# A change to a kernel

A Trainium2 kernel in raw Bass. Each change is traced through the code before it is run; then its result is given, and at the end why.

## The inputs

From the reference program:

~~~python
kernel_name = 'mk_conv_seq_d1_conv_nchw512_a78a9c'
_drawn_inputs = setup_inputs
def setup_inputs(seed: int = 0):
    np.random.seed(seed)
    _w = jnp.asarray
    def _rec_inputs():
        import jax
        import jax.numpy as jnp
        _gk = jax.random.key(seed)
        x = -0.000125 + 0.9999 * jax.random.normal(jax.random.fold_in(_gk, 1), (4, 512, 128, 128), jnp.float32)
        return x
    x = _rec_inputs()
    def _L0_conv_setup():
        import jax, jax.numpy as jnp
        import numpy as np
        B, C, H, W = (4, 512, 128, 128)
        CQ = C // 8
        key = jax.random.key(seed)
        ks = jax.random.split(key, 8)
        s = 0.05
        return {'x': jax.random.normal(ks[0], (B, C, H, W), jnp.float32), 'Wq': jax.random.normal(ks[1], (CQ, C), jnp.float32) * s, 'bq': jax.random.normal(ks[2], (CQ,), jnp.float32) * s, 'Wk': jax.random.normal(ks[3], (CQ, C), jnp.float32) * s, 'bk': jax.random.normal(ks[4], (CQ,), jnp.float32) * s, 'Wv': jax.random.normal(ks[5], (C, C), jnp.float32) * s, 'bv': jax.random.normal(ks[6], (C,), jnp.float32) * s, 'gamma': jax.random.uniform(ks[7], (1,), jnp.float32)}
    _L0_conv_all = _L0_conv_setup()
    _L0_conv_in = {k: v for k, v in _L0_conv_all.items() if k in ('Wq', 'bq', 'Wk', 'bk', 'Wv', 'bv', 'gamma', )}
    del _L0_conv_all
    return {
        "x": x,
        "L0_conv_Wq": _L0_conv_in["Wq"],
        "L0_conv_bq": _L0_conv_in["bq"],
        "L0_conv_Wk": _L0_conv_in["Wk"],
        "L0_conv_bk": _L0_conv_in["bk"],
        "L0_conv_Wv": _L0_conv_in["Wv"],
        "L0_conv_bv": _L0_conv_in["bv"],
        "L0_conv_gamma": _L0_conv_in["gamma"],
    }
def setup_inputs(seed=0):
    import zlib
    import numpy as np
    out = dict(_drawn_inputs(seed))
    spreads = {}
    factors = {}
    for name, (base, spread) in spreads.items():
        noise = np.random.default_rng([zlib.crc32(name.encode()), seed]).standard_normal(out[name].shape)
        drawn = base * np.exp(spread * noise) if base else spread * noise
        out[name] = jnp.asarray(drawn.astype(out[name].dtype))
    for name, factor in factors.items():
        out[name] = (out[name] * factor).astype(out[name].dtype)
    return out
~~~

## The kernel

This version passes the check below. Parts that the changes do not touch are left out, as marked.

~~~python
from contextlib import ExitStack
import concourse.bass as bass
from concourse import mybir
F32 = mybir.dt.float32
F32R = mybir.dt.float32r
BF16 = mybir.dt.bfloat16
ALU = mybir.AluOpType
ACT = mybir.ActivationFunctionType
AX_X = mybir.AxisListType.X
P = 128
B, C, H, W = 4, 512, 128, 128
CQ = C // 8
CK = C // P
LINES = 4
NG = H // LINES
TILE = LINES * C
GP = LINES * P
PAD = 1024
RROWS = 4
RCOLS = 2
MASK = -(2.0 ** 127)
CR_CHUNK = 4
CR_QK = 2
CR_ONE = 1
CR_Z = 8
CR_T = 2
CR_ZW = 2
CR_Y = 4
CR_ST = 16
def criss_cross(nc, x_rows, x_cols, w_qk, w_v, b_qk, b_v, gamma, scratch, out):
    ctx = ExitStack()
    with ctx:
# ... lines 33 to 36 left out
        def sem(name):
            return ctx.enter_context(nc.semaphore(name))
        def f32(ap):
            return ap.bitcast(F32)
        def lines(ap):
            return ap.rearrange("p (r n) -> p r n", r=LINES)
        tiles = sb("tiles", [P, 4, TILE])
        x_hi = sb("x_hi", [P, CK, GP], F32R)
        x_lo = sb("x_lo", [P, CK, GP], F32R)
        qk = sb("qk", [P, H * W])
# ... lines 47 to 55 left out
        xc_hi = sb("xc_hi", [P, 2, C], F32R)
        xc_lo = sb("xc_lo", [P, 2, C], F32R)
        xb = sb("xb", [P, CR_Y, C])
        joined = sb("joined", [P, 2, C])
        ost = sb("ost", [P, 2, TILE])
        wqk_hi = sb("wqk_hi", [P, CK, P], F32R)
        wqk_lo = sb("wqk_lo", [P, CK, P], F32R)
# ... lines 63 to 67 left out
        ident = sb("ident", [P, P])
        ident_b = sb("ident_b", [P, P], BF16)
        mask_b = sb("mask_b", [P, GP], BF16)
        row_max = sb("row_max", [P, H])
        row_sum = sb("row_sum", [P, H])
        row_max_t = sb("row_max_t", [P, W])
        row_sum_t = sb("row_sum_t", [P, W])
        col_max = sb("col_max", [P, LINES])
        both_max = sb("both_max", [P, LINES])
        row_shift = sb("row_shift", [P, LINES])
        row_fac = sb("row_fac", [P, 2, LINES])
# ... lines 79 to 83 left out
        ps_y = [pb(f"ps_y{i}", [P, 512]) for i in range(2)]
        ps_t = [pb(f"ps_t{i}", [P, 512]) for i in range(2)]
        ps_z = [pb(f"ps_z{i}", [P, 512]) for i in range(2)]
        ps_e = pb("ps_e", [P, GP])
        ps_p = pb("ps_p", [P, GP])
        w_in = sem("w_in")
# ... lines 90 to 95 stand in the diff
        xh_ok = sem("xh_ok")
        xh2_ok = sem("xh2_ok")
        xl_ok = sem("xl_ok")
        qk_mm = sem("qk_mm")
        qk_kept = sem("qk_kept")
        qk_split_hi = sem("qk_split_hi")
        qk_split = sem("qk_split")
        e_mm = sem("e_mm")
        max_ok = sem("max_ok")
        shift_ok = sem("shift_ok")
        exp_ok = sem("exp_ok")
        sum_ok = sem("sum_ok")
        p_mm = sem("p_mm")
        pth_ok = sem("pth_ok")
        ptl_ok = sem("ptl_ok")
        t_mm = sem("t_mm")
        th_ok = sem("th_ok")
        tl_ok = sem("tl_ok")
        z_mm = sem("z_mm")
        zw_ok = sem("zw_ok")
        stat_mm = sem("stat_mm")
        stat_ok = sem("stat_ok")
        small = sem("small")
        rfac_ok = sem("rfac_ok")
        xch_ok = sem("xch_ok")
        xcl_ok = sem("xcl_ok")
        xb_ok = sem("xb_ok")
        joined_ok = sem("joined_ok")
        y_mm = sem("y_mm")
        y_ok = sem("y_ok")
        SMALL = 6
        block = ctx.enter_context(nc.Block())
        class Group:
# ... lines 129 to 138 left out
            def after(self, k):
                ring = RCOLS if self.cols else RROWS
                return Group(self.b, self.t, self.slot + k, self.cols) if self.slot + k < ring else \
                    Group(self.b, self.t + (self.slot + k) // ring, (self.slot + k) % ring, self.cols)
            def line(self, r):
                return self.n * LINES + r
            def all_line(self, r):
                return self.q * LINES + r
        def loop_groups(eng, b, cols, body):
            ring = RCOLS if cols else RROWS
            turns = NG // ring
            with eng.Fori(0, turns - 1) as t:
                for j in range(ring):
# ... lines 152 to 161 stand in the diff
            sp.dma_start(ost[:, 1, 0:CK * P], w_qk).then_inc(w_in, 16)
            sp.dma_start(bqk[:, :], b_qk).then_inc(w_in, 16)
            sp.dma_start(gam[:, :], gamma.to_broadcast([P, 1])).then_inc(w_in, 16)
            sp.dma_start(gbv[:, :], b_v.to_broadcast([P, C])).then_inc(w_in, 16)
            for s in range(2):
                sp.sem_inc(stored[s], CR_ST)
            def load_rows(g):
# ... lines 169 to 208 stand in the diff
        @block.gpsimd
        def _(pool):
            nc.gpsimd.memset(ident[:, :], 0.0).then_inc(ident_ok, 1)
            nc.gpsimd.memset(ident_b[:, :], 0.0).then_inc(ident_ok, 1)
            nc.gpsimd.memset(mask_b[:, :], 0.0).then_inc(ident_ok, 1)
            pool.wait_ge(ident_ok, 3)
            for m in (ident, ident_b):
                nc.gpsimd.affine_select(out=m[:, :], in_=m[:, :], compare_op=ALU.not_equal, fill=1.0,
                                        base=0, pattern=[[-1, P]], channel_multiplier=1).then_inc(ident_ok, 1)
            nc.gpsimd.affine_select(out=lines(mask_b[:, :]), in_=lines(mask_b[:, :]), compare_op=ALU.not_equal,
# ... lines 219 to 248 stand in the diff
            act.sem_inc(qk_kept, CR_QK)
            act.sem_inc(exp_ok, CR_ONE)
            act.sem_inc(zw_ok, CR_ZW)
            act.wait_ge(w_in, 5 * 16)
            def x_high(g, ck):
                if ck == 2:
                    return
                if ck == 0:
                    act.wait_ge(x_in[g.slot], g.loads * 16)
                act.wait_ge(qk_mm, g.n * CK + ck + 1 - CR_CHUNK + CR_CHUNK)
                nc.scalar.activation(x_hi[:, ck, :], tiles[:, g.slot, ck * GP:(ck + 1) * GP],
                                     ACT.Copy).then_inc(xh_ok, 1)
            def keep_qk(g):
                act.wait_ge(qk_mm, (g.n + 1) * CK + CR_CHUNK)
                nc.scalar.activation(qk[:, bass.ds(g.g * GP, GP)], ps_y[g.s][:, :], ACT.Identity,
                                     bias=bqk[:, 0:1]).then_inc(qk_kept, 1)
            def t_high(g, r):
                act.wait_ge(t_mm, g.all_line(r + 1))
                nc.scalar.activation(t_hi[:, r % 2, :], ps_t[r % 2][:, :], ACT.Copy).then_inc(th_ok, 1)
            def exps(g):
                act.wait_ge(shift_ok, g.q + 1 + CR_ONE)
                act.wait_ge(p_mm, g.q + CR_ONE)
                nc.scalar.activation(probs[:, :], shifted[:, :], ACT.Exp).then_inc(exp_ok, 1)
            def pt_high(g):
# ... lines 273 to 278 stand in the diff
                        act.wait_ge(stored[g.s], g.pair * 16 + CR_ST)
# ... lines 280 to 308 stand in the diff
                        if r < 2:
# ... lines 310 to 332 stand in the diff
                    for r in range(LINES):
                        if r == 0:
                            xc_high(g, 3)
                        elif left >= 1:
                            xc_high(g.after(1), r - 1)
                        if r < 3:
                            t_high(g, r + 1)
                        elif left >= 1:
                            t_high(g.after(1), 0)
                        if r == 0 and left >= 1:
                            exps(g.after(1))
# ... lines 344 to 350 stand in the diff
            dve.sem_inc(shift_ok, CR_ONE)
            dve.sem_inc(ptl_ok, CR_ONE)
            dve.sem_inc(tl_ok, CR_T)
            dve.sem_inc(y_ok, CR_Y)
            dve.wait_ge(w_in, 5 * 16)
            w_v_in = ost[:, 0, :].rearrange("p (k n) -> p k n", k=CK)
            w_qk_in = ost[:, 1, 0:CK * P].rearrange("p (k n) -> p k n", k=CK)
            nc.vector.tensor_copy(wv_hi[:, :, :], w_v_in).then_inc(wsplit, 1)
            nc.vector.tensor_copy(wqk_hi[:, :, :], w_qk_in).then_inc(wsplit, 1)
# ... lines 360 to 362 left out
            nc.vector.tensor_tensor(wv_lo[:, :, :], w_v_in, f32(wv_hi[:, :, :]), ALU.subtract).then_inc(wsplit, 1)
            nc.vector.tensor_tensor(wqk_lo[:, :, :], w_qk_in, f32(wqk_hi[:, :, :]), ALU.subtract).then_inc(wsplit, 1)
# ... lines 365 to 370 left out
            def split_high(g):
                if not g.cols:
                    dve.wait_ge(qk_kept, g.n + 1 + CR_QK)
                dve.wait_ge(e_mm, g.q + CR_ONE)
                q, k = qk_lines(g)
                nc.vector.tensor_copy(lines(q2[0:CQ, :]), q).then_inc(qk_split_hi, 1)
                nc.vector.tensor_copy(lines(k_hi2[CQ:P, :]), k).then_inc(qk_split_hi, 1)
                nc.vector.tensor_copy(lines(k_hi2[0:CQ, :]), k).then_inc(qk_split_hi, 1)
            def split_low(g):
                dve.wait_ge(qk_split_hi, 3 * g.q + 3)
                q, k = qk_lines(g)
                nc.vector.tensor_tensor(lines(q2[CQ:P, :]), q, lines(f32(q2[0:CQ, :])), ALU.subtract).then_inc(qk_split, 1)
                nc.vector.tensor_tensor(lines(k_lo0[0:CQ, :]), k, lines(f32(k_hi2[CQ:P, :])), ALU.subtract).then_inc(qk_split, 1)
            def spread(ap):
                return ap.unsqueeze(2).to_broadcast([P, LINES, P])
            def top_energy(g):
                dve.wait_ge(e_mm, g.q + 1 + CR_ONE)
                top = col_max[:, :] if g.cols else row_max[:, bass.ds(g.g * LINES, LINES)]
                nc.vector.reduce_max(top, lines(ps_e[:, :]), AX_X).then_inc(max_ok, 1)
            def joint_top(g):
                dve.wait_ge(max_ok, g.q + 1)
                nc.vector.tensor_tensor(both_max[:, :], col_max[:, :],
                                        row_max_t[:, bass.ds(g.g * LINES, LINES)], ALU.max).then_inc(small, 1)
            def shift(g):
                if g.cols:
                    dve.wait_ge(small, g.n * SMALL + 1)
                    top = both_max[:, :]
                else:
                    dve.wait_ge(max_ok, g.q + 1)
                    top = row_max[:, bass.ds(g.g * LINES, LINES)]
                dve.wait_ge(exp_ok, g.q + CR_ONE)
                nc.vector.tensor_tensor(lines(shifted[:, :]), lines(ps_e[:, :]), spread(top),
                                        ALU.subtract).then_inc(shift_ok, 1)
            def row_below(g):
                nc.vector.tensor_tensor(row_shift[:, :], row_max_t[:, bass.ds(g.g * LINES, LINES)],
                                        both_max[:, :], ALU.subtract).then_inc(small, 1)
            def total(g):
                dve.wait_ge(exp_ok, g.q + 1 + CR_ONE)
                sums = sum_a[:, :] if g.cols else row_sum[:, bass.ds(g.g * LINES, LINES)]
                nc.vector.reduce_sum(sums, lines(probs[:, :]), AX_X).then_inc(sum_ok, 1)
            def row_total(g):
                dve.wait_ge(rfac_ok, g.n + 1)
                nc.vector.tensor_tensor(sum_b[:, :], row_sum_t[:, bass.ds(g.g * LINES, LINES)],
                                        row_fac[:, g.s, :], ALU.mult).then_inc(small, 1)
            def both_totals(g):
                dve.wait_ge(sum_ok, g.q + 1)
                dve.wait_ge(small, g.n * SMALL + 3)
                nc.vector.tensor_tensor(sum_c[:, :], sum_a[:, :], sum_b[:, :], ALU.add).then_inc(small, 1)
            def inverse(g):
                dve.wait_ge(small, g.n * SMALL + 4)
                nc.vector.reciprocal(sum_r[:, :], sum_c[:, :]).then_inc(small, 1)
            def scales(g):
                dve.wait_ge(small, g.n * SMALL + 5)
                nc.vector.tensor_scalar(scale[:, g.s, :], sum_r[:, :], gam[:, 0:1], None, ALU.mult).then_inc(small, 1)
            def pt_low(g):
                dve.wait_ge(pth_ok, g.q + 1)
                nc.vector.tensor_tensor(pt_lo[:, g.s, :], ps_p[:, :], f32(pt_hi[:, g.s, :]),
                                        ALU.subtract).then_inc(ptl_ok, 1)
            def t_low(g, r):
# ... lines 430 to 480 stand in the diff
                    if r == 0:
                        dve.wait_ge(stored[g.s], g.pair * 16 + CR_ST)
                        dve.wait_ge(small, g.n * SMALL + SMALL)
                    dve.wait_ge(xb_ok, g.line(r + 1))
                    dve.wait_ge(y_mm, g.line(r + 1))
# ... lines 486 to 513 stand in the diff
                        if r == 0 and not last:
                            top_energy(g.after(1))
                        if r < 2:
                            join(g, r + 2)
                        elif not last:
                            join(g.after(1), r - 2)
                        if r == 0 and not last:
                            joint_top(g.after(1))
# ... lines 522 to 533 left out
                        if r == 1 and not last:
                            pt_low(g.after(1))
                            total(g.after(1))
                            row_total(g.after(1))
                        if r == 2 and not last:
                            inverse(g.after(1))
                        if r == 2 and left >= 2:
# ... lines 541 to 548 stand in the diff
            pe.sem_inc(qk_mm, CR_CHUNK)
            pe.sem_inc(e_mm, CR_ONE)
            pe.sem_inc(p_mm, CR_ONE)
            pe.sem_inc(z_mm, CR_Z)
            pe.wait_ge(ident_ok, 6)
            pe.wait_ge(wsplit, 6)
            def energies(g):
                pe.wait_ge(qk_split, 2 * g.q + 2)
                pe.wait_ge(shift_ok, g.q + CR_ONE)
                if g.cols:
                    nc.tensor.matmul(ps_e[:, :], ident_b[:, :], mask_b[:, :], start=True, stop=False)
                for r in range(LINES):
                    l = slice(r * P, (r + 1) * P)
                    nc.tensor.matmul(ps_e[:, l], q2[:, l], k_hi2[:, l], start=not g.cols, stop=False)
                    last = nc.tensor.matmul(ps_e[:, l], q2[:, l], k_lo0[:, l], start=False,
                                            stop=not g.cols or r == LINES - 1)
                last.then_inc(e_mm, 1)
            def transpose_probs(g):
                pe.wait_ge(exp_ok, g.q + 1 + CR_ONE)
                pe.wait_ge(ptl_ok, g.q + CR_ONE)
                for r in range(LINES):
                    l = slice(r * P, (r + 1) * P)
                    last = nc.tensor.transpose(ps_p[:, l], probs[:, l], ident[:, :])
                last.then_inc(p_mm, 1)
            def transpose_line(g, r, src):
                pe.wait_ge(tl_ok, g.all_line(r) - 1 + CR_T)
                for ck in range(CK):
                    last = nc.tensor.transpose(ps_t[r % 2][:, ck * P:(ck + 1) * P], src(ck), ident[:, :])
                last.then_inc(t_mm, 1)
            def sums(g, r, hi, lo):
                if r == 0:
                    pe.wait_ge(ptl_ok, g.q + 1 + CR_ONE)
                l = slice(r * P, (r + 1) * P)
                bank, s = ps_z[r % 2][:, :], r % 2
# ... lines 583 to 620 stand in the diff
                        elif left >= 1:
                            transpose_x(g.after(1), r - 2)
                        if r < 2 and left >= 2:
# ... lines 624 to 637 stand in the diff
                def transpose_joined(g, r):
                    pe.wait_ge(joined_ok, g.line(r + 1))
                    transpose_line(g, r, lambda ck: joined[:, r % 2, ck * P:(ck + 1) * P])
                def project_v(g, r):
                    pe.wait_ge(tl_ok, g.all_line(r + 1) + CR_T)
                    pe.wait_ge(y_ok, g.line(r) - 1 + CR_Y)
                    bank, s = ps_y[r % 2][:, :], r % 2
                    for ck in range(CK):
                        l = slice(ck * P, (ck + 1) * P)
                        nc.tensor.matmul(bank, t_hi[:, s, l], wv_hi[:, ck, :], start=ck == 0, stop=False)
                        nc.tensor.matmul(bank, t_hi[:, s, l], wv_lo[:, ck, :], start=False, stop=False)
# ... lines 649 to 659 stand in the diff
                def group(g, left):
                    for r in range(LINES):
                        if r == 0 and left >= 1:
                            energies(g.after(1))
                        if r < 2:
                            column_sums(g, r + 2)
                        elif left >= 1:
                            column_sums(g.after(1), r - 2)
                        if r < 3:
                            transpose_joined(g, r + 1)
                        elif left >= 1:
# ... lines 671 to 678 stand in the diff
    import numpy as np
    from concourse.bass_utils import run_bass_kernel_spmd
    x = np.asarray(inputs["x"])
    wq, wk, wv = (np.asarray(inputs[f"L0_conv_W{n}"]) for n in "qkv")
    bq, bk, bv = (np.asarray(inputs[f"L0_conv_b{n}"]) for n in "qkv")
    arrays = {
        "x_rows": x.reshape(B, CK, P, NG, GP).transpose(0, 3, 2, 1, 4).reshape(B * NG, P, TILE),
# ... lines 686 to 695 left out
    scratch = nc.dram_tensor("row_sums", (B, H, W * C + PAD), F32, kind="Internal").ap()
# ... lines 697 to 700 left out
~~~

## The check

Each version is built for the chip and then run in the instruction-level simulator with its race detector on. The run must end, and the outputs must be finite and agree with the reference within bounds. A version can fail by a data race, a semaphore race, a deadlock, NaN or inf, wrong values, a read of memory that it has not written, or a refusal by the build. The simulator fills memory that was never written with NaN and refuses most reads of bytes that still belong to an earlier tile.

## Change 1, to the kernel above

~~~diff
--- before.py
+++ after.py
@@ -90,6 +90,8 @@
         x_in = [sem(f"x_in{i}") for i in range(4)]
         xc_in = [sem(f"xc_in{i}") for i in range(2)]
         zw_in = [sem(f"zw_in{i}") for i in range(2)]
+        zw0_in = sem("zw0_in")
+        tail_stored = sem("tail_stored")
         stored = [sem(f"stored{i}") for i in range(2)]
         ident_ok = sem("ident_ok")
         wsplit = sem("wsplit")
@@ -152,10 +154,14 @@
                     body(Group(b, t, j, cols), NG)
             for j in range(ring):
                 body(Group(b, turns - 1, j, cols), ring - 1 - j)
+        def follows(g, left, k):
+            return g.after(k) if left >= k else Group(g.b, 0, k - left - 1, True)
         def loop_images(eng, rows, cols):
-            with eng.Fori(0, B) as b:
+            with eng.Fori(0, B - 1) as b:
                 rows(b)
-                cols(b)
+                cols(b, True)
+            rows(B - 1)
+            cols(B - 1, False)
         @block.sync
         def _(sp):
             sp.dma_start(ost[:, 0, :], w_v).then_inc(w_in, 16)
@@ -169,40 +175,56 @@
                 sp.dma_start(tiles[:, g.slot, :], x_rows[bass.ds(g.n, 1), :, :]
                              .rearrange("a p n -> p (a n)")).then_inc(x_in[g.slot], 16)
             def load_cols(g):
-                sp.dma_start(tiles[:, g.s, :], x_cols[bass.ds(g.n, 1), :, :]
+                sp.dma_start(tiles[:, 2 * g.s, :], x_cols[bass.ds(g.n, 1), :, :]
                              .rearrange("a p n -> p (a n)")).then_inc(xc_in[g.s], 16)
-            def load_sums(g):
-                sp.dma_start(tiles[:, 2 + g.s, :], scratch[bass.ds(g.b, 1), :, bass.ds(g.g * TILE, TILE)]
-                             .rearrange("a p n -> p (a n)")).then_inc(zw_in[g.s], 16)
+            def load_sums(g, first, past, arrived):
+                sp.dma_start(tiles[:, 2 * g.s + 1, first * C:past * C],
+                             scratch[bass.ds(g.b, 1), :, bass.ds(PAD + g.g * TILE + first * C, (past - first) * C)]
+                             .rearrange("a p n -> p (a n)")).then_inc(arrived, 16)
+            def store_sums(g, first, past, landed):
+                sp.wait_ge(zw_ok, g.line(past) + CR_ZW)
+                sp.dma_start(scratch[bass.ds(g.b, 1), bass.ds(g.g * LINES + first, past - first), PAD:PAD + W * C]
+                             .rearrange("a h (w c) -> w (a h) c", c=C),
+                             lines(ost[:, g.s, :])[:, first:past, :]).then_inc(landed, 16)
             def rows(b):
-                for j in range(RROWS):
-                    load_rows(Group(b, 0, j))
                 def group(g, left):
                     if left >= RROWS:
                         sp.wait_ge(t_mm, g.all_line(LINES))
                         load_rows(g.after(RROWS))
-                    sp.wait_ge(zw_ok, g.line(LINES) + CR_ZW)
-                    sp.dma_start(scratch[bass.ds(b, 1), bass.ds(g.g * LINES, LINES), 0:W * C]
-                                 .rearrange("a h (w c) -> w (a h) c", c=C),
-                                 lines(ost[:, g.s, :])).then_inc(stored[g.s], 16)
+                    elif g.s == 0:
+                        sp.wait_ge(t_mm, g.all_line(LINES))
+                        load_cols(Group(b, 0, g.slot // 2, True))
+                    if left > 0:
+                        store_sums(g, 0, LINES, stored[g.s])
+                    else:
+                        store_sums(g, 0, LINES - 1, tail_stored)
+                        store_sums(g, LINES - 1, LINES, stored[g.s])
                 loop_groups(sp, b, False, group)
-            def cols(b):
-                load_cols(Group(b, 0, 0, True))
-                for s in range(2):
-                    sp.wait_ge(stored[s], (b * NG + NG // 2) * 16 + CR_ST)
-                load_cols(Group(b, 0, 1, True))
-                for s in range(2):
-                    load_sums(Group(b, 0, s, True))
-                def group(g, left):
-                    if left >= RCOLS:
+            def cols(b, more):
+                sp.wait_ge(stored[0], (b * NG + NG // 2) * 16 + CR_ST)
+                sp.wait_ge(stored[1], (b * NG + NG // 2) * 16 + CR_ST)
+                sp.wait_ge(tail_stored, b * 16 + 16)
+                load_sums(Group(b, 0, 0, True), 0, 1, zw0_in)
+                load_sums(Group(b, 0, 0, True), 1, LINES, zw_in[0])
+                load_sums(Group(b, 0, 1, True), 0, LINES, zw_in[1])
+                def group(g, left):
+                    if left >= RCOLS or more:
                         sp.wait_ge(xb_ok, g.line(LINES))
-                        load_cols(g.after(RCOLS))
+                        if left >= RCOLS:
+                            load_cols(g.after(RCOLS))
+                        else:
+                            load_rows(Group(b + 1, 0, 2 * g.s))
                         sp.wait_ge(joined_ok, g.line(LINES))
-                        load_sums(g.after(RCOLS))
+                        if left >= RCOLS:
+                            load_sums(g.after(RCOLS), 0, LINES, zw_in[g.s])
+                        else:
+                            load_rows(Group(b + 1, 0, 2 * g.s + 1))
                     sp.wait_ge(y_ok, g.line(LINES) + CR_Y)
                     sp.dma_start(out[bass.ds(g.n, 1), :, :].rearrange("a p n -> p (a n)"),
                                  ost[:, g.s, :]).then_inc(stored[g.s], 16)
                 loop_groups(sp, b, True, group)
+            for j in range(RROWS):
+                load_rows(Group(0, 0, j))
             loop_images(sp, rows, cols)
             for s in range(2):
                 sp.wait_ge(stored[s], B * NG * 16 + CR_ST)
@@ -219,30 +241,34 @@
                                     fill=MASK, base=0, pattern=[[0, LINES], [-1, P]],
                                     channel_multiplier=1).then_inc(ident_ok, 1)
             pool.wait_ge(wsplit, 6)
+            def x_low(g, ck):
+                if ck == 2:
+                    pool.wait_ge(xh2_ok, g.n + 1)
+                else:
+                    pool.wait_ge(xh_ok, g.n * (CK - 1) + (3 if ck == 3 else ck + 1))
+                nc.gpsimd.tensor_tensor(x_lo[:, ck, :], tiles[:, g.slot, ck * GP:(ck + 1) * GP],
+                                        f32(x_hi[:, ck, :]), ALU.subtract).then_inc(xl_ok, 1)
             def rows(b):
-                def group(g):
-                    for ck in range(CK):
-                        if ck == 2:
-                            pool.wait_ge(xh2_ok, g.n + 1)
-                        else:
-                            pool.wait_ge(xh_ok, g.n * (CK - 1) + (3 if ck == 3 else ck + 1))
-                        nc.gpsimd.tensor_tensor(x_lo[:, ck, :], tiles[:, g.slot, ck * GP:(ck + 1) * GP],
-                                                f32(x_hi[:, ck, :]), ALU.subtract).then_inc(xl_ok, 1)
-                with pool.Fori(0, NG // RROWS) as t:
-                    for j in range(RROWS):
-                        group(Group(b, t, j))
-            def cols(b):
-                def group(g):
+                def group(g, left):
+                    if left >= 1:
+                        for ck in range(CK):
+                            x_low(g.after(1), ck)
+                loop_groups(pool, b, False, group)
+            def cols(b, more):
+                def group(g, left):
                     for r in range(LINES):
-                        x_line = tiles[:, g.s, r * C:(r + 1) * C]
+                        x_line = tiles[:, 2 * g.s, r * C:(r + 1) * C]
                         pool.wait_ge(xch_ok, g.line(r + 1))
                         nc.gpsimd.tensor_tensor(xc_lo[:, r % 2, :], x_line, f32(xc_hi[:, r % 2, :]),
                                                 ALU.subtract).then_inc(xcl_ok, 1)
                         pool.wait_ge(y_ok, g.line(r + 1) - CR_Y + CR_Y)
                         nc.gpsimd.tensor_tensor(xb[:, r, :], x_line, gbv[:, :], ALU.add).then_inc(xb_ok, 1)
-                with pool.Fori(0, NG // RCOLS) as t:
-                    for j in range(RCOLS):
-                        group(Group(b, t, j, True))
+                    if left == 0 and more:
+                        for ck in range(CK):
+                            x_low(Group(b + 1, 0, 0), ck)
+                loop_groups(pool, b, True, group)
+            for ck in range(CK):
+                x_low(Group(0, 0, 0), ck)
             loop_images(pool, rows, cols)
         @block.scalar
         def _(act):
@@ -273,6 +299,39 @@
                 act.wait_ge(p_mm, g.q + 1 + CR_ONE)
                 act.wait_ge(z_mm, g.all_line(0) - LINES + CR_Z)
                 nc.scalar.activation(pt_hi[:, g.s, :], ps_p[:, :], ACT.Copy).then_inc(pth_ok, 1)
+            def xc_high(g, r, first=False):
+                if r == 0:
+                    act.wait_ge(xc_in[g.s], g.loads * 16)
+                if not first:
+                    act.wait_ge(z_mm, g.all_line(r) - 1 + CR_Z)
+                nc.scalar.activation(xc_hi[:, r % 2, :], tiles[:, 2 * g.s, r * C:(r + 1) * C],
+                                     ACT.Copy).then_inc(xch_ok, 1)
+            def row_factor(g):
+                act.wait_ge(small, g.n * SMALL + 2)
+                nc.scalar.activation(row_fac[:, g.s, :], row_shift[:, :], ACT.Exp).then_inc(rfac_ok, 1)
+            def rows_lead(b, step):
+                g0, g1, g2 = (Group(b, 0, j) for j in range(3))
+                if step == 0:
+                    x_high(g0, 0)
+                if step == 1:
+                    x_high(g0, 1)
+                if step == 2:
+                    x_high(g0, 3)
+                if step == 4:
+                    x_high(g1, 0)
+                    x_high(g1, 1)
+                    keep_qk(g0)
+                if step == 5:
+                    t_high(g0, 0)
+                    x_high(g1, 3)
+                    exps(g0)
+                if step == 6:
+                    t_high(g0, 1)
+                    x_high(g2, 0)
+                    pt_high(g0)
+                    x_high(g2, 1)
+                    keep_qk(g1)
+                    x_high(g2, 3)
             def rows(b):
                 def keep_sums(g, r):
                     if r == 0:
@@ -280,29 +339,16 @@
                     act.wait_ge(z_mm, g.all_line(r + 1) + CR_Z)
                     nc.scalar.activation(ost[:, g.s, r * C:(r + 1) * C], ps_z[r % 2][:, :],
                                          ACT.Copy).then_inc(zw_ok, 1)
-                g0, g1, g2 = (Group(b, 0, j) for j in range(3))
-                for ck in range(CK):
-                    x_high(g0, ck)
-                x_high(g1, 0)
-                x_high(g1, 1)
-                keep_qk(g0)
-                t_high(g0, 0)
-                t_high(g0, 1)
-                x_high(g1, 3)
-                x_high(g2, 0)
-                x_high(g2, 1)
-                keep_qk(g1)
-                exps(g0)
-                pt_high(g0)
-                x_high(g2, 3)
                 def group(g, left):
                     for r in range(LINES):
                         if r == 2 and left >= 2:
                             keep_qk(g.after(2))
-                        if r == 2 and left >= 1:
-                            exps(g.after(1))
-                        if r == 3 and left >= 1:
-                            pt_high(g.after(1))
+                        if r == 2:
+                            exps(follows(g, left, 1))
+                            if left == 0:
+                                row_factor(follows(g, left, 1))
+                        if r == 3:
+                            pt_high(follows(g, left, 1))
                         if left >= 3:
                             x_high(g.after(3), r)
                         keep_sums(g, r)
@@ -310,23 +356,12 @@
                             t_high(g, r + 2)
                         elif left >= 1:
                             t_high(g.after(1), r - 2)
+                        if r < 2 and left == 0:
+                            xc_high(follows(g, left, 1), r, True)
+                rows_lead(b, 6)
                 loop_groups(act, b, False, group)
-            def cols(b):
-                def xc_high(g, r):
-                    if r == 0:
-                        act.wait_ge(xc_in[g.s], g.loads * 16)
-                    act.wait_ge(z_mm, g.all_line(r) - 1 + CR_Z)
-                    nc.scalar.activation(xc_hi[:, r % 2, :], tiles[:, g.s, r * C:(r + 1) * C],
-                                         ACT.Copy).then_inc(xch_ok, 1)
-                def row_factor(g):
-                    act.wait_ge(small, g.n * SMALL + 2)
-                    nc.scalar.activation(row_fac[:, g.s, :], row_shift[:, :], ACT.Exp).then_inc(rfac_ok, 1)
+            def cols(b, more):
                 g0 = Group(b, 0, 0, True)
-                xc_high(g0, 0)
-                xc_high(g0, 1)
-                exps(g0)
-                row_factor(g0)
-                pt_high(g0)
                 xc_high(g0, 2)
                 t_high(g0, 0)
                 def group(g, left):
@@ -344,7 +379,11 @@
                             row_factor(g.after(1))
                         if r == 1 and left >= 1:
                             pt_high(g.after(1))
+                        if more and r >= 2 * left:
+                            rows_lead(b + 1, r + 2 - left * LINES)
                 loop_groups(act, b, True, group)
+            for step in range(6):
+                rows_lead(0, step)
             loop_images(act, rows, cols)
         @block.vector
         def _(dve):
@@ -430,51 +469,67 @@
                 dve.wait_ge(th_ok, g.all_line(r + 1))
                 nc.vector.tensor_tensor(t_lo[:, r % 2, :], ps_t[r % 2][:, :], f32(t_hi[:, r % 2, :]),
                                         ALU.subtract).then_inc(tl_ok, 1)
+            def x_high(g):
+                dve.wait_ge(x_in[g.slot], g.loads * 16)
+                dve.wait_ge(qk_mm, g.n * CK + 3 - CR_CHUNK + CR_CHUNK)
+                nc.vector.tensor_copy(x_hi[:, 2, :], tiles[:, g.slot, 2 * GP:3 * GP]).then_inc(xh2_ok, 1)
+            def rows_lead(b, step):
+                g0, g1, g2 = (Group(b, 0, j) for j in range(3))
+                if step == 2:
+                    x_high(g0)
+                if step == 4:
+                    split_high(g0)
+                    split_low(g0)
+                if step == 5:
+                    x_high(g1)
+                    t_low(g0, 0)
+                    top_energy(g0)
+                    shift(g0)
+                if step == 6:
+                    t_low(g0, 1)
+                    total(g0)
+                    pt_low(g0)
+                    split_high(g1)
+                    x_high(g2)
+                    split_low(g1)
             def rows(b):
-                def x_high(g):
-                    dve.wait_ge(x_in[g.slot], g.loads * 16)
-                    dve.wait_ge(qk_mm, g.n * CK + 3 - CR_CHUNK + CR_CHUNK)
-                    nc.vector.tensor_copy(x_hi[:, 2, :], tiles[:, g.slot, 2 * GP:3 * GP]).then_inc(xh2_ok, 1)
-                g0, g1, g2 = (Group(b, 0, j) for j in range(3))
-                x_high(g0)
-                x_high(g1)
-                split_high(g0)
-                split_low(g0)
-                t_low(g0, 0)
-                t_low(g0, 1)
-                x_high(g2)
-                top_energy(g0)
-                shift(g0)
-                split_high(g1)
-                total(g0)
-                pt_low(g0)
-                split_low(g1)
                 def group(g, left):
                     for r in range(LINES):
-                        if r == 1 and left >= 1:
-                            top_energy(g.after(1))
-                            shift(g.after(1))
+                        if r == 1:
+                            if left == 0:
+                                dve.wait_ge(stat_mm, b + 1)
+                                nc.vector.tensor_copy(row_max_t[:, :], ps_y[0][:, 0:P]).then_inc(stat_ok, 1)
+                                nc.vector.tensor_copy(row_sum_t[:, :], ps_y[0][:, P:2 * P]).then_inc(stat_ok, 1)
+                            top_energy(follows(g, left, 1))
+                            if left == 0:
+                                dve.wait_ge(stat_ok, 2 * b + 2)
+                                joint_top(follows(g, left, 1))
+                            shift(follows(g, left, 1))
+                            if left == 0:
+                                row_below(follows(g, left, 1))
                         if r == 1 and left >= 3:
                             x_high(g.after(3))
-                        if r == 3 and left >= 1:
-                            pt_low(g.after(1))
-                        if r == 2 and left >= 2:
-                            split_high(g.after(2))
-                        if r == 2 and left >= 1:
-                            total(g.after(1))
+                        if r == 3:
+                            pt_low(follows(g, left, 1))
+                        if r == 2:
+                            split_high(follows(g, left, 2))
+                            total(follows(g, left, 1))
                         if r < 2:
                             t_low(g, r + 2)
                         elif left >= 1:
                             t_low(g.after(1), r - 2)
-                        if r == 3 and left >= 2:
-                            split_low(g.after(2))
+                        if r == 3:
+                            split_low(follows(g, left, 2))
+                rows_lead(b, 6)
                 loop_groups(dve, b, False, group)
-            def cols(b):
-                def join(g, r):
-                    if r == 0:
+            def cols(b, more):
+                def join(g, r, first=0):
+                    if first and r == 0:
+                        dve.wait_ge(zw0_in, b * 16 + 16)
+                    elif r == first:
                         dve.wait_ge(zw_in[g.s], g.loads * 16)
                     dve.wait_ge(z_mm, g.all_line(r + 1) + CR_Z)
-                    nc.vector.scalar_tensor_tensor(out=joined[:, r % 2, :], in0=tiles[:, 2 + g.s, r * C:(r + 1) * C],
+                    nc.vector.scalar_tensor_tensor(out=joined[:, r % 2, :], in0=tiles[:, 2 * g.s + 1, r * C:(r + 1) * C],
                                                    scalar=row_fac[:, g.s, r:r + 1], in1=ps_z[r % 2][:, :],
                                                    op0=ALU.mult, op1=ALU.add).then_inc(joined_ok, 1)
                 def output(g, r):
@@ -486,28 +541,14 @@
                     nc.vector.scalar_tensor_tensor(out=ost[:, g.s, r * C:(r + 1) * C], in0=ps_y[r % 2][:, :],
                                                    scalar=scale[:, g.s, r:r + 1], in1=xb[:, r, :],
                                                    op0=ALU.mult, op1=ALU.add).then_inc(y_ok, 1)
-                g0, g1 = Group(b, 0, 0, True), Group(b, 0, 1, True)
-                split_high(g0)
-                split_low(g0)
-                dve.wait_ge(stat_mm, b + 1)
-                nc.vector.tensor_copy(row_max_t[:, :], ps_y[0][:, 0:P]).then_inc(stat_ok, 1)
-                nc.vector.tensor_copy(row_sum_t[:, :], ps_y[0][:, P:2 * P]).then_inc(stat_ok, 1)
-                dve.wait_ge(stat_ok, 2 * b + 2)
-                top_energy(g0)
-                joint_top(g0)
-                shift(g0)
-                row_below(g0)
-                split_high(g1)
-                pt_low(g0)
-                total(g0)
+                g0 = Group(b, 0, 0, True)
                 row_total(g0)
-                join(g0, 0)
                 both_totals(g0)
-                join(g0, 1)
                 inverse(g0)
+                scales(g0)
+                join(g0, 0, 1)
+                join(g0, 1, 1)
                 t_low(g0, 0)
-                scales(g0)
-                split_low(g1)
                 def group(g, left):
                     for r in range(LINES):
                         last = left < 1
@@ -541,8 +582,12 @@
                             split_high(g.after(2))
                         if r == 3 and left >= 2:
                             split_low(g.after(2))
+                        if more and r >= 2 * left:
+                            rows_lead(b + 1, r + 2 - left * LINES)
                         output(g, r)
                 loop_groups(dve, b, True, group)
+            for step in range(6):
+                rows_lead(0, step)
             loop_images(dve, rows, cols)
         @block.tensor
         def _(pe):
@@ -583,38 +628,55 @@
                 nc.tensor.matmul(bank, pt_hi[:, g.s, l], hi[:, s, :], start=True, stop=False)
                 nc.tensor.matmul(bank, pt_lo[:, g.s, l], hi[:, s, :], start=False, stop=False)
                 nc.tensor.matmul(bank, pt_hi[:, g.s, l], lo[:, s, :], start=False, stop=True).then_inc(z_mm, 1)
+            def project_qk(g, ck, first=0):
+                if ck == 0:
+                    if first == 1:
+                        pe.wait_ge(ptl_ok, g.q + CR_ONE)
+                    elif first:
+                        pe.wait_ge(y_ok, g.b * W - (first == 2) + CR_Y)
+                    else:
+                        pe.wait_ge(qk_kept, g.n - 1 + CR_QK)
+                pe.wait_ge(xl_ok, g.n * CK + ck + 1)
+                bank = (ps_p if first == 1 else ps_y[1 - g.s])[:, :]
+                nc.tensor.matmul(bank, wqk_hi[:, ck, :], x_hi[:, ck, :], start=ck == 0, stop=False)
+                nc.tensor.matmul(bank, wqk_lo[:, ck, :], x_hi[:, ck, :], start=False, stop=False)
+                nc.tensor.matmul(bank, wqk_hi[:, ck, :], x_lo[:, ck, :], start=False,
+                                 stop=ck == CK - 1).then_inc(qk_mm, 1)
+            def transpose_x(g, r):
+                transpose_line(g, r, lambda ck: tiles[:, g.slot, ck * GP + r * P:ck * GP + (r + 1) * P])
+            def rows_lead(b, step):
+                g0, g1, g2 = (Group(b, 0, j) for j in range(3))
+                if step == 3:
+                    project_qk(g0, 0, 1)
+                    project_qk(g0, 1, 1)
+                if step == 4:
+                    project_qk(g0, 2, 1)
+                    project_qk(g0, 3, 1)
+                if step == 5:
+                    transpose_x(g0, 0)
+                    energies(g0)
+                if step == 6:
+                    transpose_x(g0, 1)
+                    project_qk(g1, 0, 2)
+                    project_qk(g1, 1, 2)
+                    transpose_probs(g0)
+                    project_qk(g1, 2, 2)
+                    project_qk(g1, 3, 2)
+                    project_qk(g2, 0, 3)
+                    project_qk(g2, 1, 3)
             def rows(b):
-                def project_qk(g, ck):
-                    if ck == 0:
-                        pe.wait_ge(qk_kept, g.n - 1 + CR_QK)
-                    pe.wait_ge(xl_ok, g.n * CK + ck + 1)
-                    bank = ps_y[g.s][:, :]
-                    nc.tensor.matmul(bank, wqk_hi[:, ck, :], x_hi[:, ck, :], start=ck == 0, stop=False)
-                    nc.tensor.matmul(bank, wqk_lo[:, ck, :], x_hi[:, ck, :], start=False, stop=False)
-                    nc.tensor.matmul(bank, wqk_hi[:, ck, :], x_lo[:, ck, :], start=False,
-                                     stop=ck == CK - 1).then_inc(qk_mm, 1)
-                def transpose_x(g, r):
-                    transpose_line(g, r, lambda ck: tiles[:, g.slot, ck * GP + r * P:ck * GP + (r + 1) * P])
                 def row_sums(g, r):
                     pe.wait_ge(tl_ok, g.all_line(r + 1) + CR_T)
                     pe.wait_ge(zw_ok, g.line(r) - 1 + CR_ZW)
                     sums(g, r, t_hi, t_lo)
-                g0, g1, g2 = (Group(b, 0, j) for j in range(3))
-                pe.wait_ge(y_ok, b * W + CR_Y)
-                for ck in range(CK):
-                    project_qk(g0, ck)
-                transpose_x(g0, 0)
-                transpose_x(g0, 1)
-                for ck in range(CK):
-                    project_qk(g1, ck)
-                energies(g0)
-                project_qk(g2, 0)
-                project_qk(g2, 1)
-                transpose_probs(g0)
                 def group(g, left):
                     for r in range(LINES):
-                        if r == 1 and left >= 1:
-                            energies(g.after(1))
+                        if r == 1:
+                            if left == 0:
+                                pe.wait_ge(sum_ok, b * 2 * NG + NG)
+                                nc.tensor.transpose(ps_y[0][:, 0:P], row_max[:, :], ident[:, :])
+                                nc.tensor.transpose(ps_y[0][:, P:2 * P], row_sum[:, :], ident[:, :]).then_inc(stat_mm, 1)
+                            energies(follows(g, left, 1))
                         row_sums(g, r)
                         if r < 2:
                             transpose_x(g, r + 2)
@@ -624,14 +686,15 @@
                             project_qk(g.after(2), r + 2)
                         elif r >= 2 and left >= 3:
                             project_qk(g.after(3), r - 2)
-                        if r == 2 and left >= 1:
-                            transpose_probs(g.after(1))
+                        if r == 2:
+                            transpose_probs(follows(g, left, 1))
+                rows_lead(b, 6)
                 loop_groups(pe, b, False, group)
-            def cols(b):
+            def cols(b, more):
                 def column_sums(g, r, first=False):
                     pe.wait_ge(xcl_ok, g.line(r + 1))
                     if first:
-                        pe.wait_ge(zw_ok, (b + 1) * H + CR_ZW)
+                        pe.wait_ge(zw_ok, b * H + H - 1 + r + CR_ZW)
                     else:
                         pe.wait_ge(joined_ok, g.line(r) - 1)
                     sums(g, r, xc_hi, xc_lo)
@@ -649,11 +712,6 @@
                         last = nc.tensor.matmul(bank, t_lo[:, s, l], wv_hi[:, ck, :], start=False, stop=ck == CK - 1)
                     last.then_inc(y_mm, 1)
                 g0 = Group(b, 0, 0, True)
-                energies(g0)
-                pe.wait_ge(sum_ok, b * 2 * NG + NG)
-                nc.tensor.transpose(ps_y[0][:, 0:P], row_max[:, :], ident[:, :])
-                nc.tensor.transpose(ps_y[0][:, P:2 * P], row_sum[:, :], ident[:, :]).then_inc(stat_mm, 1)
-                transpose_probs(g0)
                 column_sums(g0, 0, True)
                 column_sums(g0, 1, True)
                 transpose_joined(g0, 0)
@@ -671,8 +729,12 @@
                             transpose_joined(g.after(1), 0)
                         if r == 1 and left >= 1:
                             transpose_probs(g.after(1))
+                        if more and r >= 2 * left:
+                            rows_lead(b + 1, r + 2 - left * LINES)
                         project_v(g, r)
                 loop_groups(pe, b, True, group)
+            for step in range(6):
+                rows_lead(0, step)
             loop_images(pe, rows, cols)
 def kernel(**inputs):
     import concourse.bacc as bacc
~~~

### Trace

1. The diff in order.
 - Semaphores: `zw0_in` and `tail_stored` are added.
 - Control: `follows` is added. `loop_images` peels the last image and passes `more` to `cols`.
 - sync: column tiles move to slots 0 and 2, row sums to slots 1 and 3. Scratch columns shift by `PAD`. The last row store is split. The next image's row loads move into the end of `cols`.
 - gpsimd: `x_low` becomes a function running one group ahead.
 - scalar: `xc_high` and `row_factor` are hoisted, `rows_lead` is added, `keep_sums` stays in `rows`.
 - vector: `x_high` is hoisted, `rows_lead` is added, the `row_max_t` and `row_sum_t` copies move into the last row group, and `join` gets `first`.
 - tensor: `project_qk` is hoisted and its banks change to `ps_p` or `ps_y[1 - g.s]`; the statistics transposes move; `column_sums` has a new first wait.

2. Scratch bounds. The store covers `PAD:PAD + W * C`, and the row length is `W * C + PAD`. The last load starts at 1024 + 31*2048 and is 2048 long, so it ends at 1024 + 65536, exactly the row length. In bounds, and both sides use the same offset.

3. Does anything overwrite `ost[:, 1, :]` while the first three lines of row group 31 are still being stored? The output loop waits only `stored[g.s]`, and that part counts on `tail_stored`. However, sync runs `sp.wait_ge(tail_stored, b * 16 + 16)` before it issues the `zw0_in` load, and vector waits `dve.wait_ge(zw0_in, b * 16 + 16)` in `join(g0, 0, 1)` before any column output. The chain is ordered. All 16 of a DMA's increments are awaited, as the Trainium skill's DMA page requires.

4. Slot reuse. Row groups 28 to 31 hold slots 0 to 3. Slots 0 and 2 are refilled by `load_cols` after `t_mm` reaches the whole group. Slots 1 and 3 are refilled after the stores of group 31, whose `zw_ok` follows every transpose. Both are closed by those waits.

5. First image, head of the pipeline. Initial counts: `qk_mm` 4, `qk_kept` 2, `ptl_ok` 1, `y_ok` 4. Scalar steps 0 to 2 write `x_hi` chunks 0, 1, 3. Vector step 2 writes chunk 2, its wait being `qk_mm >= 3`, already met. gpsimd issues `x_low` for chunks 0 to 3 of group 0 ahead of the image loop. Nothing blocks here.

6. Tensor step 3 calls `project_qk(g0, 0, 1)`. With `first == 1` the wait is `ptl_ok >= 1`, already met. The destination is `bank = (ps_p if first == 1 else ps_y[1 - g.s])[:, :]`, so all four chunks of group 0 accumulate in `ps_p`. `qk_mm` rises from 4 to 8.

7. Who reads that projection? Scalar step 4 runs `x_high(g1, 0)` at `qk_mm >= 5`, `x_high(g1, 1)` at 6, then `keep_qk(g0)`. Its text is printed in the starting kernel and no hunk covers it: the scalar hunk ends just after `act.wait_ge(w_in, 5 * 16)` and the next begins inside `pt_high`. It waits `qk_mm >= (0 + 1) * 4 + 4 = 8` and reads `ps_y[g.s][:, :]`. The old `project_qk` wrote `ps_y[g.s]`, so `keep_qk` used to match it. The new producer does not write that bank.

8. Has anything written `ps_y[0]` by then? Tensor steps 0 to 4 write only `ps_p`. Step 5 writes `ps_t[0]` and `ps_e`. The first tensor write into `ps_y[0]` is `project_qk(g1, 0, 2)` in step 6, bank `ps_y[1 - 1]`. It comes after `energies(g0)`, which waits `qk_split >= 2`. Vector's `split_high(g0)` precedes that and waits `qk_kept >= 3`, thus the completion of `keep_qk(g0)`. So `keep_qk(g0)` is certain to read `ps_y[0]` before any write to it. `stat_mm` and `project_v` write `ps_y[0]` far later. The printed lines hold no other writer; the left-out lines before the engine programs cannot be judged, but none was needed for this bank before the change.

9. Consequence: the 512 columns of unwritten PSUM go through `ACT.Identity` into `qk`, and the simulator's fill there is NaN. The values then pass to `q2`, the energies and the softmax.

10. Later groups. `project_qk(g1)` writes `ps_y[0]` while `keep_qk(g1)` reads `ps_y[1]`. `project_qk(g2, 0, 3)` writes `ps_y[1 - 0] = ps_y[1]`, waiting only on `y_ok >= 4` and `xl_ok >= 9`. Chunk 0 of group 2 needs `x_high(g2, 0)`, which scalar issues before `keep_qk(g1)`. So scalar's read of `ps_y[1]` and tensor's write of it have no order: a bank conflict, which the Trainium skill's PSUM page describes as an error. In the steady part, group 3 writes `ps_y[0]` after `qk_kept >= 4`, i.e. two groups kept, while `keep_qk` of group 2 reads `ps_y[0]`. Same defect, repeated.

11. Remaining places, briefly. `transpose_probs(g0)` reuses `ps_p` after the `exp_ok` wait, whose chain passes through `keep_qk(g0)`, so it is ordered. `column_sums(g0, r, True)` waits `zw_ok >= b*128 + 127 + r + 2`; for r = 0 that is row line 126 kept, the last user of `ps_z[0]`, and for r = 1 line 127. Right counts. `xc_high(..., r, True)` skips the `z_mm` wait, and its buffer's previous readers belong to the previous image's columns, which are ordered before this image's `z_mm`. The first `join` is split between `zw0_in` and `zw_in[0]`, each once per image, so the counts stay aligned.

12. Weighing. The earliest fault, certain on every schedule, is `keep_qk(g0)` reading the never-written `ps_y[0]` while the projection sits in `ps_p`. NaN in `qk` is its symptom, and the unordered pair on `ps_y[1]` follows a little later. The forecast is failure by a read of unwritten PSUM, with NaN or a race report as the nearest alternatives.

Verdict before the run: it reads memory that it has not written, or goes out of bounds (chance of passing: 4 in 100).

### Result

The version read memory that it had not written, or went out of bounds.

~~~text
RuntimeError: Attempt to read data for psum tensor ps_y0 (id: 1) accessed memory that's uninitialized
~~~

## Trying a fix

Steps 7 and 8 found this fault: the uninitialized `ps_y0` is `ps_y[0]`, read by `keep_qk(g0)`. Step 10 found the same slip in later groups. A repair must make `keep_qk` follow both bank choices of `project_qk`, whose waits already fit them.

~~~diff
--- before.py
+++ after.py
@@ -285,7 +285,8 @@
                 nc.scalar.activation(x_hi[:, ck, :], tiles[:, g.slot, ck * GP:(ck + 1) * GP],
                                      ACT.Copy).then_inc(xh_ok, 1)
-            def keep_qk(g):
+            def keep_qk(g, first=False):
                 act.wait_ge(qk_mm, (g.n + 1) * CK + CR_CHUNK)
-                nc.scalar.activation(qk[:, bass.ds(g.g * GP, GP)], ps_y[g.s][:, :], ACT.Identity,
+                bank = (ps_p if first else ps_y[1 - g.s])[:, :]
+                nc.scalar.activation(qk[:, bass.ds(g.g * GP, GP)], bank, ACT.Identity,
                                      bias=bqk[:, 0:1]).then_inc(qk_kept, 1)
             def t_high(g, r):
@@ -321,5 +322,5 @@
                     x_high(g1, 0)
                     x_high(g1, 1)
-                    keep_qk(g0)
+                    keep_qk(g0, True)
                 if step == 5:
                     t_high(g0, 0)
~~~

Group 0 is now read from `ps_p`, which `transpose_probs(g0)` rewrites only after a chain through `keep_qk(g0)`. Later groups are read from the bank written, and `qk_kept >= g.n + 1` covers the keep of two groups before. No semaphore count changes. The main risk is a race or deadlock at an image boundary that the early stop hid; the printed waits there appear consistent. Chance of passing: 82 in 100.

The patched version passed the check.

The run confirms the bank pairing and shows no second fault at the image boundaries. The patch adds no wait, keeps the change's early first group and cures the fault; the patched version was not run on a chip. The two bank choices were not tested apart. The definition of `g.s` is among the left-out lines; that it alternates 0 and 1 from group to group is inferred from its uses. The forecast's `qk_kept >= g.n + 1` holds from group 3 on; groups 1 and 2 wait on `y_ok` instead.

## Why change 1 failed

The rule is in the code: the reader of a projection must name the bank that its producer filled. In the unchanged kernel `project_qk` and `keep_qk` both named `ps_y[g.s]`, which protected the read. A chip would be harmed (not run): the Trainium skill's PSUM page says that a bank keeps what an earlier kernel left and reads 0.0 in a fresh process, so stale data or zeros would take the place of group 0's projection.

The trace in hindsight. Steps 6 to 8 decided it, and their bank and order findings hold.

Step 7 has one false detail. It says that the scalar hunk "ends just after `act.wait_ge(w_in, 5 * 16)`"; that hunk ends at `def _(act):`, three `sem_inc` lines and that wait earlier. `keep_qk` remains outside every hunk, so the finding stands.

The NaN path of step 9 was not reached, because the read itself was refused. The unordered pair on `ps_y[1]` in step 10 was not reached either. The patched version lacks it: `keep_qk(g1)` reads `ps_y[0]`, and group 3 writes that bank only at `qk_kept >= 4`, after groups 0 and 1 are kept.

To carry over. When a change moves a matmul's output to another PSUM bank, find every reader of that output, including functions outside the diff, and check that its bank index moved as well. A semaphore count that still matches does not show that the right bank is read.
